# Sums of squares for the B/C norm in the attention pairs: one four-quadrant matmul group per two pairs, two buffers of squares, and a standard-deviation tile of its own

A Trainium2 kernel in raw Bass, reviewed for correctness before it was run.

## The reference

~~~python
import numpy as np
import jax
import jax.numpy as jnp
def _softmax(x, axis=-1):
    return jax.nn.softmax(x, axis=axis)
def _gelu(x):
    return jax.nn.gelu(x, approximate=True)
def _silu(x):
    return jax.nn.silu(x)
def _sigmoid(x):
    return jax.nn.sigmoid(x)
def _layernorm(x, axis=-1, eps=1e-05):
    m = jnp.mean(x, axis=axis, keepdims=True)
    v = jnp.var(x, axis=axis, keepdims=True)
    return (x - m) / jnp.sqrt(v + eps)
def _scatter_add(tgt, idx, src, axis=0):
    return tgt.at[idx].add(src)
def _segment_sum(src, seg, n):
    return jax.ops.segment_sum(src, seg, n)
kernel_name = 'mk_macaron_d1_jaxref_r8_a5039a'
def setup_inputs(seed: int=0):
    np.random.seed(seed)
    _w = jnp.asarray
    def _L0_attn_setup():
        import jax, jax.numpy as jnp
        import numpy as np
        EPS = 1e-06
        def rmsnorm(x, w):
            return x * jax.lax.rsqrt(jnp.mean(x * x, axis=-1, keepdims=True) + EPS) * w
        def rope(x, freqs):
            xr = x.reshape(x.shape[:-1] + (-1, 2))
            c, s = (jnp.cos(freqs), jnp.sin(freqs))
            x0, x1 = (xr[..., 0], xr[..., 1])
            return jnp.stack([x0 * c - x1 * s, x0 * s + x1 * c], axis=-1).reshape(x.shape)
        B_, L, D = (2, 256, 256)
        Din, H, P, N = (512, 64, 64, 128)
        key = jax.random.key(seed)
        ks = jax.random.split(key, 10)
        sd = lambda fan: 1.0 / np.sqrt(fan)
        f32 = jnp.float32
        return {'x': jax.random.normal(ks[0], (B_, L, D), f32), 'Wx': (jax.random.normal(ks[1], (Din, D)) * sd(D)).astype(f32), 'Wz': (jax.random.normal(ks[2], (Din, D)) * sd(D)).astype(f32), 'WB': (jax.random.normal(ks[3], (H * N, D)) * sd(D)).astype(f32), 'WC': (jax.random.normal(ks[4], (H * N, D)) * sd(D)).astype(f32), 'Wdt': jax.random.uniform(ks[5], (H, D), f32, -0.0001, 0.0001), 'Wlam': (jax.random.normal(ks[6], (H, D)) * sd(D)).astype(f32), 'Wth': (jax.random.normal(ks[7], (H * (N // 2), D)) * sd(D)).astype(f32), 'A_log': jnp.log(jnp.linspace(1.0, N, H)).astype(f32), 'Bn_w': jnp.ones((N,), f32), 'Cn_w': jnp.ones((N,), f32), 'B_bias': jnp.ones((H, N), f32), 'C_bias': jnp.ones((H, N), f32), 'Wout': (jax.random.normal(ks[8], (D, Din)) * sd(Din)).astype(f32)}
    _L0_attn_in = _L0_attn_setup()
    def _L0_ffn_setup():
        import jax, jax.numpy as jnp
        import numpy as np
        TOP_K = 8
        key = jax.random.key(seed)
        ks = jax.random.split(key, 5)
        B, S, H, I, E = (1, 256, 256, 96, 64)
        scale = 0.02
        return {'hidden_states': jax.random.normal(ks[0], (B, S, H), jnp.float32), 'Wr': jax.random.normal(ks[1], (E, H), jnp.float32) * scale, 'Wg': jax.random.normal(ks[2], (E, H, I), jnp.float32) * scale, 'Wu': jax.random.normal(ks[3], (E, H, I), jnp.float32) * scale, 'Wd': jax.random.normal(ks[4], (E, I, H), jnp.float32) * scale}
    _L0_ffn_in = _L0_ffn_setup()
    _d = {'L0_attn_x': _L0_attn_in['x'], 'L0_attn_Wx': _L0_attn_in['Wx'], 'L0_attn_Wz': _L0_attn_in['Wz'], 'L0_attn_WB': _L0_attn_in['WB'], 'L0_attn_WC': _L0_attn_in['WC'], 'L0_attn_Wdt': _L0_attn_in['Wdt'], 'L0_attn_Wlam': _L0_attn_in['Wlam'], 'L0_attn_Wth': _L0_attn_in['Wth'], 'L0_attn_A_log': _L0_attn_in['A_log'], 'L0_attn_Bn_w': _L0_attn_in['Bn_w'], 'L0_attn_Cn_w': _L0_attn_in['Cn_w'], 'L0_attn_B_bias': _L0_attn_in['B_bias'], 'L0_attn_C_bias': _L0_attn_in['C_bias'], 'L0_attn_Wout': _L0_attn_in['Wout'], 'L0_ffn_Wr': _L0_ffn_in['Wr'], 'L0_ffn_Wg': _L0_ffn_in['Wg'], 'L0_ffn_Wu': _L0_ffn_in['Wu'], 'L0_ffn_Wd': _L0_ffn_in['Wd']}
    _x0 = _d['L0_attn_x']
    _d['L0_attn_x'] = jax.random.normal(jax.random.fold_in(jax.random.key(seed), 1), (4, 512, 256), dtype=_x0.dtype)
    del _x0
    return _d
def reference(L0_attn_x, L0_attn_Wx, L0_attn_Wz, L0_attn_WB, L0_attn_WC, L0_attn_Wdt, L0_attn_Wlam, L0_attn_Wth, L0_attn_A_log, L0_attn_Bn_w, L0_attn_Cn_w, L0_attn_B_bias, L0_attn_C_bias, L0_attn_Wout, L0_ffn_Wr, L0_ffn_Wg, L0_ffn_Wu, L0_ffn_Wd):
    def _L0_attn_ref(x, Wx, Wz, WB, WC, Wdt, Wlam, Wth, A_log, Bn_w, Cn_w, B_bias, C_bias, Wout):
        import jax, jax.numpy as jnp
        import numpy as np
        EPS = 1e-06
        def rmsnorm(x, w):
            return x * jax.lax.rsqrt(jnp.mean(x * x, axis=-1, keepdims=True) + EPS) * w
        def rope(x, freqs):
            xr = x.reshape(x.shape[:-1] + (-1, 2))
            c, s = (jnp.cos(freqs), jnp.sin(freqs))
            x0, x1 = (xr[..., 0], xr[..., 1])
            return jnp.stack([x0 * c - x1 * s, x0 * s + x1 * c], axis=-1).reshape(x.shape)
        B_, L, D = x.shape
        H = A_log.shape[0]
        N = B_bias.shape[1]
        Din = Wx.shape[0]
        P = Din // H
        xp = x @ Wx.T
        z = x @ Wz.T
        Bm = (x @ WB.T).reshape(B_, L, H, N)
        Cm = (x @ WC.T).reshape(B_, L, H, N)
        Bm = rmsnorm(Bm, Bn_w) + B_bias
        Cm = rmsnorm(Cm, Cn_w) + C_bias
        dt = jax.nn.softplus(x @ Wdt.T)
        lam = jax.nn.sigmoid(x @ Wlam.T)
        theta = (x @ Wth.T).reshape(B_, L, H, N // 2)
        theta_cumsum = jnp.cumsum(theta * dt[..., None], axis=1)
        Bm = rope(Bm, theta_cumsum)
        Cm = rope(Cm, theta_cumsum)
        xh = xp.reshape(B_, L, H, P)
        A = -jnp.exp(A_log)
        alpha = jnp.exp(dt * A)
        beta = (1.0 - lam) * dt * alpha
        gamma = lam * dt
        def step(carry, inputs):
            h, B_prev, x_prev = carry
            Bt, Ct, xt, at, bt, gt = inputs
            h = at[..., None, None] * h + jnp.einsum('bh,bhn,bhp->bhnp', bt, B_prev, x_prev) + jnp.einsum('bh,bhn,bhp->bhnp', gt, Bt, xt)
            yt = jnp.einsum('bhn,bhnp->bhp', Ct, h)
            return ((h, Bt, xt), yt)
        h0 = jnp.zeros((B_, H, N, P), x.dtype)
        carry0 = (h0, jnp.zeros((B_, H, N), x.dtype), jnp.zeros((B_, H, P), x.dtype))
        seq = (Bm.transpose(1, 0, 2, 3), Cm.transpose(1, 0, 2, 3), xh.transpose(1, 0, 2, 3), alpha.transpose(1, 0, 2), beta.transpose(1, 0, 2), gamma.transpose(1, 0, 2))
        _, ys = jax.lax.scan(step, carry0, seq)
        y = ys.transpose(1, 0, 2, 3).reshape(B_, L, H * P)
        y = y * jax.nn.silu(z)
        return y @ Wout.T
    def _L0_ffn_ref(hidden_states, Wr, Wg, Wu, Wd):
        import jax, jax.numpy as jnp
        import numpy as np
        TOP_K = 8
        B, S, H = hidden_states.shape
        E = Wr.shape[0]
        T = B * S
        x = hidden_states.reshape(T, H)
        logits = jnp.einsum('th,eh->te', x, Wr)
        probs = jax.nn.softmax(logits.astype(jnp.float32), axis=-1)
        w, idx = jax.lax.top_k(probs, TOP_K)
        w = w / jnp.sum(w, axis=-1, keepdims=True)
        w = w.astype(x.dtype)
        combine = jnp.zeros((T, E), x.dtype).at[jnp.arange(T)[:, None], idx].add(w)
        gate = jnp.einsum('th,ehi->eti', x, Wg)
        up = jnp.einsum('th,ehi->eti', x, Wu)
        h = jax.nn.silu(gate) * up
        out = jnp.einsum('eti,eih,te->th', h, Wd, combine)
        return out.reshape(B, S, H)
    x = L0_attn_x
    x = x + 0.5 * _L0_ffn_ref(_layernorm(x, axis=-1), L0_ffn_Wr, L0_ffn_Wg, L0_ffn_Wu, L0_ffn_Wd)
    x = x + _L0_attn_ref(_layernorm(x, axis=-1), L0_attn_Wx, L0_attn_Wz, L0_attn_WB, L0_attn_WC, L0_attn_Wdt, L0_attn_Wlam, L0_attn_Wth, L0_attn_A_log, L0_attn_Bn_w, L0_attn_Cn_w, L0_attn_B_bias, L0_attn_C_bias, L0_attn_Wout)
    x = x + 0.5 * _L0_ffn_ref(_layernorm(x, axis=-1), L0_ffn_Wr, L0_ffn_Wg, L0_ffn_Wu, L0_ffn_Wd)
    return x
_drawn_inputs = setup_inputs
def setup_inputs(seed=0):
    import zlib
    import numpy as np
    out = dict(_drawn_inputs(seed))
    spreads = {'L0_attn_Bn_w': (1.0, 0.6),
     'L0_attn_Cn_w': (1.0, 0.6),
     'L0_attn_B_bias': (1.0, 0.2),
     'L0_attn_C_bias': (1.0, 0.2)}
    factors = {'L0_attn_Wdt': 64.0,
     'L0_attn_Wth': 3.48,
     'L0_ffn_Wr': 8.0,
     'L0_ffn_Wg': 8.0,
     'L0_ffn_Wu': 8.0,
     'L0_ffn_Wd': 8.0}
    for name, (base, spread) in spreads.items():
        noise = np.random.default_rng([zlib.crc32(name.encode()), seed]).standard_normal(out[name].shape)
        drawn = base * np.exp(spread * noise) if base else spread * noise
        out[name] = jnp.asarray(drawn.astype(out[name].dtype))
    for name, factor in factors.items():
        out[name] = (out[name] * factor).astype(out[name].dtype)
    return out
~~~

## The kernel before

This version passed the check below.

Parts that the change does not touch are left out, as marked.

~~~python
from contextlib import ExitStack, nullcontext
import numpy as np
import concourse.bass as bass
from concourse import mybir
F32 = mybir.dt.float32
F32R = mybir.dt.float32r
I32, U32 = mybir.dt.int32, mybir.dt.uint32
ALU = mybir.AluOpType
ACT = mybir.ActivationFunctionType
AX_X = mybir.AxisListType.X
P = 128
BATCH, SEQ, D = 4, 512, 256
SG = 2
KD = D // P
NE, NI, TOPK = 64, 96, 8
TT = SEQ // P
RT = SG * TT
NH2 = BATCH // SG
NRB = 2 * NE
LB = NRB + NE
HEAD = NE // 2
RING = 4
NXG, NWD, NYS = 3, 5, 3
AHEAD, BACK, LAST = 2, 2, 4
NI2 = 2 * NI
SLOTS = LB * P
NH, HP, NS = 64, 8, 128
NP = NH // 2
CL = 64
NC = SEQ // CL
DIN = NH * HP
KI = DIN // P
UN = 4
PW = 2 * HP
ENDW = 2 * HP * NC
ROWW = 2 * SEQ + ENDW
BCW, THW = 4 * KD * P, KD * P
ATW = BCW + THW
EPS_LN, EPS_NORM = 1e-5, 1e-6
MAGIC = 12582912.0
TWO_PI = 6.283185
class Signal:
    def __init__(self, every, ctx, nc, name, ahead=0, unit=1):
        self.sem, self.first, self.unit = ctx.enter_context(nc.semaphore(name)), 1 + ahead, unit
        every.append(self)
    def at(self, n):
        return n * self.unit + self.first
def split_matmul(e, dst, pairs, start, stop):
    n, c, ins = len(pairs) * 3, 0, None
    for (ah, al), (mh, ml) in pairs:
        for a, m in ((ah, mh), (al, mh), (ah, ml)):
            ins = e.matmul(dst, a, m, start=start and c == 0, stop=stop and c == n - 1,
                           skip_group_check=not (start and stop))
            c += 1
    return ins
def build(nc, x_in, w_gu, w_down, w_router, w_att, w_x, w_z, w_dtl, w_dth, a_log, w_out, bias_in, norm_w_in,
          rank_in, ident_in, cst_in, out):
    with ExitStack() as ctx:
        signals = []
        def ev(name, ahead=0):
            return Signal(signals, ctx, nc, name, ahead)
        def arr(name):
            return Signal(signals, ctx, nc, name, unit=16)
        def soft(name):
            return Signal(signals, ctx, nc, name, ahead=-1, unit=16)
        def sb_in(c):
            return lambda name, shape, dt=F32: c.enter_context(nc.sbuf_tensor(name, shape, dt))
        psum = lambda name, shape: ctx.enter_context(nc.psum_tensor(name, shape, F32))
# ... lines 69 to 76 left out
        std, rstd = sb("std", [P, TT]), sb("rstd", [P, TT])
        eps_ln, eps_nm, magic, half_pi = (sb(n, [P, 1]) for n in ("eps_ln", "eps_nm", "magic", "half_pi"))
        mean_w = sb("mean_w", [P, P])
        ident = sb("ident", [P, P])
        wr_sb = sb("wr_sb", [P, KD, NE])
        CST = {}
        at_col = 0
        for n, w in (("shift_mask", SEQ), ("diag_mask", CL), ("last_row", 1), ("head_mask", 4),
                     ("chunk_mask", 2), ("one_hot", 62)):
            CST[n] = (at_col, w)
            at_col += w
        cst = sb("cst", [P, at_col])
        constant = lambda n: cst[:, CST[n][0]:CST[n][0] + CST[n][1]]
        one_hot = constant("one_hot")
        before, every = sb("before", [P, P], F32R), sb("every", [P, P], F32R)
        col = sb("col", [P, 2])
# ... lines 93 to 116 left out
            wd = [sb(f"wd{i}", [NI, D]) for i in range(NWD)]
            xgT = [sb(f"xgT{i}", [P, KD, P]) for i in range(3)]
            sg, hh = ([sb(f"{n}{i}", [P, NI]) for i in range(2)] for n in ("sg", "hh"))
            hT = [sb(f"hT{i}", [NI, P]) for i in range(2)]
            ys = [sb(f"ys{i}", [P, 4, D]) for i in range(NYS)]
            with ExitStack() as route_ctx:
                sb = sb_in(route_ctx)
                xn1, xc1, sq1 = (sb(n, [P, KD, SEQ]) for n in ("xn1", "xc1", "sq1"))
                lg, ex, rest = (sb(n, [P, RT, NE]) for n in ("lg", "ex", "rest"))
                comb = rest
                chosen = sb("chosen", [P, RT, NE], F32R)
            rows_of = lambda a: [a[:, i, j * D:(j + 1) * D] for i in range(KD) for j in range(SEQ // D)]
            flat = lambda a: a[:, :, :].rearrange("p t n -> p (t n)")
            yk = [[a[:, k, :] for k in range(TOPK)] for a in xt] + [
                rows_of(xc) + rows_of(sq), rows_of(xc1) + rows_of(sq1)]
            acc = rows_of(xn1) + [flat(a)[:, i * D:(i + 1) * D] for a in (lg, ex) for i in range(2)]
        xd, yd = (nc.dram_tensor(n, [SLOTS, D], F32, kind="Internal").ap() for n in ("xd", "yd"))
        watt_dram = nc.dram_tensor("watt_dram", [NP, P, 2, ATW], F32R, kind="Internal").ap().bitcast(F32)
        attn_ctx = ctx
        sb = sb_in(attn_ctx)
        xbc = [sb(f"xbc{i}", [P, 4, SEQ]) for i in range(4)]
        rot = [sb(f"rot{i}", [P, 4, SEQ]) for i in range(2)]
        tmp = sb("tmp", [P, 4, SEQ])
        ths, nfr = (sb(n, [P, SEQ]) for n in ("ths", "nfr"))
        sq4 = sb("sq4", [P, 4, SEQ])
        btr = sb("btr", [P, 2, SEQ])
        x1 = sb("x1", [P, NH, TT, HP])
        rho = sb("rho", [P, NH, TT])
        x1p = [sb(f"x1p{i}", [P, P]) for i in range(4)]
        xwp = [sb(f"xwp{i}", [P, P]) for i in range(2)]
        st_in = bank[7][:, 0:ENDW]
        st = sb("st", [P, 32 * NC])
        ysb = sb("ysb", [P, TT, DIN])
        decay_t = sb("decay_t", [P, NC, NP, 2])
        dt_bc, al_bc = ([sb(f"{n}{i}", [P, SEQ]) for i in range(2)] for n in ("dt_bc", "al_bc"))
        end_bc = [sb(f"end_bc{i}", [P, ENDW]) for i in range(4)]
        rr_bc = [sb(f"rr_bc{i}", [P, 4, SEQ]) for i in range(2)]
        wb, th = ([sb(f"{n}{i}", [P, 2, w], F32R) for i in range(2)] for n, w in (("wb", BCW), ("th", THW)))
        wb_raw, th_raw = keep[:, 0:4, :].rearrange("p t d -> p (t d)"), sb("th_raw", [P, D])
        stage = [sb("stage0", [P, D]), th_raw]
        wx_sb = xbc[3][:, 0:KD, :]
        wz_sb = xbc[0][:, 0:KD, :]
        wo_sb = xbc[0][:, KD:, :].rearrange("p a b -> p (a b)").rearrange("p (f m) -> p f m", f=KI)
        wdtl_sb = xbc[2][:, 0, 0:KD * 2 * NH].rearrange("p (k n) -> p k n", k=KD)
        wdth_sb = xbc[2][:, 1, 0:KD * NH].rearrange("p (k n) -> p k n", k=KD)
        neg_a = sb("neg_a", [NH, 1])
        bias = sb("bias", [P, NP, 4])
        norm_w = sb("norm_w", [P, 4])
        stdr = decay_t[0:36, :, :, :].rearrange("p k q a -> p (k q a)")
        NORM_ROWS = slice(28, 36)
        rc_in, rc = sb("rc_in", [P, 32]), sb("rc", [P, 32])
        dks = [xc[:, i, :] for i in range(2)]
        m1, own = sq[:, 0, :], sq[:, 1, :]
        cinv = sq[:, 0, 0:TT * NH].rearrange("p (t n) -> p t n", t=TT)
        one, cum = sb("one", [P, 1]), sb("cum", [P, SEQ])
        ones = one[:, :].to_broadcast([P, SEQ])
        ytmp = cum[0:CL, 0:SEQ // 2]
        afr = ths
        dth = rot[0][0:NH, 0, :]
        alpha = rot[0][0:NH, 1, :]
        alpha0 = rot[0][0:NH, 2, :]
        dect = rot[0][0:NH, 3, :]
        hrow = rot[1][0:NH, 0:3, :].rearrange("p a b -> p (a b)")[:, 0:ROWW]
        dtk = tmp[:, 0, :].rearrange("p (s t n) -> p s t n", s=2, t=TT)
        lamk = tmp[:, 1, :].rearrange("p (s t n) -> p s t n", s=2, t=TT)
        gam = tmp[:, 2, 0:TT * NH].rearrange("p (t n) -> p t n", t=TT)
        oml = tmp[:, 2, TT * NH:].rearrange("p (t n) -> p t n", t=TT)
        dlt = tmp[:, 3, 0:TT * NH].rearrange("p (t n) -> p t n", t=TT)
        coef = tmp[:, 3, TT * NH:].rearrange("p (t n) -> p t n", t=TT)
        silu_z = [sq4[:, f, :] for f in range(KI)]
        gated = rot[1]
        row_dram = nc.dram_tensor("row_dram", [NP, 2, ROWW], F32, kind="Internal").ap()
        rr_dram = [nc.dram_tensor(f"rr_dram{i}", [8, SEQ], F32, kind="Internal").ap() for i in range(2)]
        a_const, a_x = arr("a_const"), arr("a_x")
        a_wgu, a_out = arr("a_wgu"), arr("a_out")
        a_yz = arr("a_yz")
        a_zf, a_sc = [arr(f"a_zf{i}") for i in range(NH2)], soft("a_sc")
        a_sp = [soft(f"a_sp{i}") for i in range(2)]
        a_xg, a_wd, a_ys = ([arr(f"{n}{i}") for i in range(c)] for n, c in (("a_xg", NXG), ("a_wd", NWD), ("a_ys", NYS)))
        a_yk = [soft(f"a_yk{i}") for i in range(2 * RING)]
        e_init, e_phase = ev("e_init"), ev("e_phase")
        e_mean, e_xc, e_sq, e_var, e_std, e_rstd, e_xn, e_xh, e_xl = (
            ev(n) for n in "e_mean e_xc e_sq e_var e_std e_rstd e_xn e_xh e_xl".split())
        e_lg, e_sub, e_ex, e_chain, e_mask, e_rank, e_tc, e_row = (
            ev(n) for n in "e_lg e_sub e_ex e_chain e_mask e_rank e_tc e_row".split())
        e_idx, e_owner, e_w8, e_xtT, e_xt = (ev(n) for n in "e_idx e_owner e_w8 e_xtT e_xt".split())
        e_xgT, e_xe, e_gu, e_sl, e_hh, e_hTm, e_hT, e_dn, e_ys = (
            ev(n) for n in "e_xgT e_xe e_gu e_sl e_hh e_hTm e_hT e_dn e_ys".split())
        e_cm, e_aT = ev("e_cm"), ev("e_aT")
        e_xo = ev("e_xo")
        def unread(e, dst, n):
            for _ in range(n):
                e.matmul(dst.rearrange("p (t n) -> p t n", n=P), before[:, :], every[:, :].unsqueeze(1).to_broadcast([P, TT, P]), start=True, stop=True)
        def end_phase(e, n, turning=0):
# ... lines 211 to 214 left out
        def stream(s):
            if isinstance(s, int):
                return lambda k: xs[:, s, k, :]
            return lambda k: xs[:, bass.ds(s, 1), k, :].rearrange("p a t -> p (a t)")
        e_rb = ev("e_rb")
        LN_TILES = [(xc, sq, xn, xh, xl, std, rstd, bank[2], bank[3]),
# ... lines 221 to 258 left out
        def layernorm_act(e, r, streams, b=None):
            runs = [(r + i, x) + LN_TILES[i] for i, x in enumerate(streams)]
            for r, x, xc, sq, xn, h, l, std, rstd, mb, vb in runs:
                e.wait_ge(e_xc.sem, e_xc.at(r + 1))
                e.activation(sq[:, :, :], xc[:, :, :], ACT.Square).then_inc(e_sq.sem, 1)
            for r, x, xc, sq, xn, h, l, std, rstd, mb, vb in runs:
                e.wait_ge(e_var.sem, e_var.at(r + 1))
                e.activation(std[:, :], vb[:, 0:TT], ACT.Sqrt, bias=eps_ln[:, 0:1]).then_inc(e_std.sem, 1)
            for r, x, xc, sq, xn, h, l, std, rstd, mb, vb in runs if b is not None else ():
                for k in range(KD):
                    e.wait_ge(e_xn.sem, e_xn.at(KD * r + k + 1))
                    e.activation(h[:, k, :], xn[:, k, 0:SEQ], ACT.Copy).then_inc(e_xh.sem, 1)
        CHAIN = 50
# ... lines 272 to 275 left out
        half_streams = lambda h: [stream(h * SG + s) for s in range(SG)]
        per_half = lambda a, h, n: a[:, h * n:h * n + n] if isinstance(h, int) else a[:, bass.ds(h * n, n)]
        def route_pe(e, g, h, r):
            e.wait_ge(e_xt.sem, e_xt.at(4 * g))
# ... lines 280 to 296 left out
            e.wait_ge(e_mask.sem, e_mask.at(g + 1))
            e.matmul(rkb[:, :], before[:, :], chosen[:, :, :].rearrange("p t n -> p (t n)"), start=True, stop=False, skip_group_check=True)
            for t in range(RT - 1):
                n = RT - 1 - t
                e.matmul(rkb[:, (t + 1) * NE:].rearrange("p (t n) -> p t n", n=NE), every[:, :],
                         chosen[:, t, :].unsqueeze(1).to_broadcast([P, n, NE]), start=False, stop=t == RT - 2, skip_group_check=True)
            for t in range(RT):
                ins = e.matmul(cntb, every[:, :], chosen[:, t, :], start=t == 0, stop=t == RT - 1)
# ... lines 305 to 430 left out
        GI = {0: 0, 2: 1, 3: 2}
# ... lines 432 to 487 left out
        START, LATE = 110, 10
# ... lines 489 to 492 left out
        def blocks_pe(e, c):
            B = c * LB
# ... lines 495 to 547 left out
        def blocks_act(e, c):
            B = c * LB
# ... lines 550 to 574 left out
        def blocks_dve(e, c):
            B = c * LB
# ... lines 577 to 602 left out
        def blocks_sp(e, c):
            B = c * LB
# ... lines 605 to 621 left out
            def load_down(n, v):
                if B + n >= NWD:
                    e.wait_ge(e_dn.sem, e_dn.at(B + n - NWD + 1))
                e.dma_start(wd[(B + n) % NWD][:, :], w_down[v] if isinstance(v, int) else w_down[bass.ds(v, 1), :, :].rearrange("a i d -> (a i) d")).then_inc(a_wd[(B + n) % NWD].sem, 16)
            def store_y(q):
                r = B // 4 + q
# ... lines 628 to 697 left out
        GR = 16
# ... lines 699 to 708 left out
        def gather_prep_pool(e, b):
            for i in range(NP):
# ... lines 711 to 715 left out
                if b > 0 and i == GR // 2:
                    e.wait_ge(e_yT.sem, e_yT.at(KI * b))
                    e.nop(nofuse=True)
                if i >= GR and i % 4 == 0:
# ... lines 720 to 784 left out
        W = [bank[4], bank[5], bank[6], bank[7]]
        XBANK = [bank[0], bank[1]]
        SSB, YB = bank[2], bank[3]
# ... lines 788 to 829 left out
        def prep_act(e, b):
# ... lines 831 to 843 left out
            e.activation(hm(sp_e), hm(sp_e), ACT.Exp, scale=-1.0)
            e.activation(tm(sp_e), tm(sp_e), ACT.Exp, scale=-1.0).then_inc(e_pc.sem, 1)
            e.activation(neg_a[:, :], neg_a[:, :], ACT.Exp).then_inc(e_pc.sem, 1)
            A_act(e, b * NP, 0, [1])
            e.wait_ge(e_pc.sem, e_pc.at(6 * b + 3))
            e.activation(neg_a[:, :], neg_a[:, :], ACT.Copy, scale=-1.0).then_inc(e_pc.sem, 1)
            e.wait_ge(e_pu.sem, e_pu.at(b + 1))
            e.activation(hm(sp_l), hm(sp_u), ACT.Ln)
# ... lines 852 to 854 left out
            e.wait_ge(e_p6.sem, e_p6.at(b + 1))
            e.activation(alpha, dth, ACT.Exp, scale=neg_a[:, 0:1]).then_inc(e_pc.sem, 1)
            A_act(e, b * NP + 1, 1, [0, 1])
            A_act(e, b * NP + 1, 1, [2, 3])
            R_act(e, b * (NP // 2))
            e.wait_ge(e_p5.sem, e_p5.at(b + 1))
            src = W[2][CL:P, :].rearrange("p (k a q) -> p k q a", k=NC, a=2)
            e.activation(decay_t[CL:P, :, :, :], src, ACT.Copy).then_inc(e_p3.sem, 1)
            if is_first(b):
                wb_high_act(e, 2, 0, 1)
        PREP_STEPS = 12
# ... lines 866 to 981 left out
        def attn_load_sp(e, b):
            wb_load_sp(e, b, 0, 0)
            th_load_sp(e, b, 0, 0)
            for dst, src in ((wx_sb, w_x), (wdtl_sb, w_dtl), (wdth_sb, w_dth),
                             (bias, bias_in), (norm_w, norm_w_in), (neg_a, a_log)):
                e.dma_start(dst[:], src).then_inc(a_aw.sem, 16)
            if is_first(b):
# ... lines 989 to 1004 left out
        def prep_sp(e, b):
            e.wait_ge(e_p4.sem, e_p4.at(b + 1))
            e.nop(nofuse=True)
            for a in range(2):
                r = slice(a * NP, (a + 1) * NP)
                e.dma_start(row_dram[:, a, 0:SEQ], hrow[r, 0:SEQ]).then_inc(a_roww.sem, 16)
                e.dma_start(row_dram[:, a, 2 * SEQ:ROWW], hrow[r, 2 * SEQ:ROWW]).then_inc(a_roww.sem, 16)
# ... lines 1012 to 1026 left out
        def row_sp(e, dst, q, cols, sem):
            for a in range(2):
                src = row_dram[q] if isinstance(q, int) else row_dram[bass.ds(q, 1)].rearrange("a r w -> (a r) w")
                half = slice(CL * a, CL * a + CL)
                e.dma_start(dst[half, :], src[a:a + 1, cols].to_broadcast([CL, cols.stop - cols.start])).then_inc(sem, 16)
        def dt_sp(e, q, j):
            row_sp(e, dt_bc[j % 2], q, slice(0, SEQ), a_dt[j % 2].sem)
        def al_sp(e, q, j):
            row_sp(e, al_bc[j % 2], q, slice(SEQ, 2 * SEQ), a_al[j % 2].sem)
        def end_sp(e, q, j):
            row_sp(e, end_bc[j % 4], q, slice(2 * SEQ, ROWW), a_end[j % 4].sem)
        def T_pe(e, m, j, cnt):
            if cnt is None:
# ... lines 1040 to 1056 left out
        def T_act2(e, m, j):
            e.wait_ge(e_cum.sem, e_cum.at(m + 1))
            e.wait_ge(e_nfr.sem, e_nfr.at(m))
            e.activation(W[2][:, :], cum[:, :], ACT.Identity, bias=magic[:, 0:1]).then_inc(e_rnd.sem, 1)
        def T_act3(e, m, j):
            e.wait_ge(e_nfr.sem, e_nfr.at(m + 1))
            e.activation(afr[:, :], nfr[:, :], ACT.Abs).then_inc(e_afr.sem, 1)
            e.wait_ge(e_t.sem, e_t.at(2 * m))
            e.activation(cs_sn[:, 1, :], nfr[:, :], ACT.Sin, scale=-TWO_PI)
            e.wait_ge(e_afr.sem, e_afr.at(m + 1))
            e.activation(cs_sn[:, 0, :], afr[:, :], ACT.Sin, scale=-TWO_PI, bias=half_pi[:, 0:1]).then_inc(e_cs.sem, 1)
        by_turns = lambda i: XBANK[i % 2]
        behind_transposes = lambda i: XBANK[i % 2]
        def A_pe(e, m, j, cnt, parts=range(4), of=by_turns):
            if parts[0] == 0 and cnt is None:
                e.wait_ge(e_wbs.sem, e_wbs.at(m + 1))
            elif parts[0] == 0:
                e.wait_ge(a_wb[j % 2].sem, a_wb[j % 2].at(cnt))
            for i in parts:
                if of is by_turns:
                    e.wait_ge(e_X.sem, e_X.at(4 * m + i - 1))
                elif i < 2:
                    e.wait_ge(e_bt.sem, e_bt.at(2 * (m - 4) + 1 + i))
                else:
                    e.wait_ge(e_X.sem, e_X.at(4 * m + i - 1))
                split_matmul(e, of(i)[:, :], [(pair_w(wb[j % 2], i, k), xpair[k]) for k in range(KD)],
                             True, True).then_inc(e_pj.sem, 1)
        def ss_pe(e, m, j):
            if j % 2 == 0:
                e.wait_ge(e_sr.sem, e_sr.at(m // 2 if isinstance(m, int) else m >> 1))
            e.wait_ge(e_X.sem, e_X.at(4 * (m + 1)))
            for eo in range(2):
                for ty in range(2):
                    first = 30 - 28 * (1 - ty) - 2 * (j % 2)
                    ins = e.matmul(SSB[32 * ty:32 * ty + 32, :], one_hot[:, first:first + 32], sq4[:, 2 * ty + eo, :],
                                   start=j % 2 == 0 and eo == 0, stop=j % 2 == 1 and eo == 1, skip_group_check=True)
            ins.then_inc(e_ssm.sem, 1)
        def A_act(e, m, j, parts=range(4), of=by_turns):
            if parts[0] == 0:
                e.wait_ge(e_t.sem, e_t.at(2 * (m - 3)))
            for i in parts:
                e.wait_ge(e_pj.sem, e_pj.at(4 * m + i + 1))
                e.activation(xbc[j % 4][:, i, :], of(i)[:, :], ACT.Copy, scale=norm_w[:, i:i + 1])
                e.wait_ge(e_ssm.sem, e_ssm.at(m))
                e.activation(sq4[:, i, :], of(i)[:, :], ACT.Square).then_inc(e_X.sem, 1)
        def R_act(e, gm):
            e.wait_ge(e_ssm.sem, e_ssm.at(2 * (gm + 1)))
            e.wait_ge(a_r1.sem, a_r1.at(gm))
            e.activation(stdr, SSB[0:36, :], ACT.Sqrt, scale=1.0 / NS, bias=eps_nm[0:36, 0:1]).then_inc(e_sr.sem, 1)
        def R_dve(e, gm):
            e.wait_ge(a_r1.sem, a_r1.at(gm + 1))
            e.wait_ge(a_r2.sem, a_r2.at(gm))
            e.reciprocal(rc[:, :], rc_in[:, :]).then_inc(e_rc.sem, 1)
        e_rc = ev("e_rc")
        def R_sp1(e, gm):
            e.wait_ge(e_sr.sem, e_sr.at(gm + 1))
            e.nop(nofuse=True)
            e.wait_ge(e_rc.sem, e_rc.at(gm))
            e.nop(nofuse=True)
            e.dma_start(rc_in[:, :], stdr[NORM_ROWS, :].rearrange("r (c w) -> r c w", w=32)).then_inc(a_r1.sem, 16)
        def R_sp2(e, gm, par):
            e.wait_ge(e_rc.sem, e_rc.at(gm + 1))
            e.nop(nofuse=True)
            e.dma_start(rr_dram[par].rearrange("r (c w) -> (r c) w", w=32), rc[:, :]).then_inc(a_r2.sem, 16)
        def R_sp3(e, gm, par):
            e.wait_ge(a_r2.sem, a_r2.at(gm + 1))
            e.nop(nofuse=True)
            e.wait_ge(e_xcc.sem, e_xcc.at(2 * (gm - 1)))
            e.nop(nofuse=True)
            for a in range(2):
                src = rr_dram[par].rearrange("(g a) t -> a g t", a=2)[a:a + 1]
                e.dma_start(rr_bc[par][CL * a:CL * a + CL, :, :], src.to_broadcast([CL, 4, SEQ])).then_inc(a_rr[par].sem, 16)
        def F_dve1(e, n, j, cnt):
            e.wait_ge(e_X.sem, e_X.at(4 * (n + 1)))
            par = (j // 2) % 2
            if j % 2 == 0:
                e.wait_ge(a_rr[par].sem, a_rr[par].at(2 * cnt))
            for ty, dst in ((0, e_xb), (1, e_xcc)):
                r = rr_bc[par][:, 2 * ty + j % 2, :]
                both = xbc[j][:, 2 * ty:2 * ty + 2, :]
                e.tensor_tensor(both, both, r.unsqueeze(1).to_broadcast([P, 2, SEQ]), ALU.mult).then_inc(dst.sem, 1)
        def F_dve2(e, n, j, cnt):
            p2, dk = j % 2, dks[j % 2]
            e.wait_ge(a_al[j % 2].sem, a_al[j % 2].at(2 * cnt))
# ... lines 1141 to 1148 left out
        def F_dve3(e, n, j, q, types):
# ... lines 1150 to 1154 left out
            X, R = xbc[j], rot[j % 2]
            for ty in types:
                bias_of = lambda i: bias[:, bass.ds(q, 1) if not isinstance(q, int) else slice(q, q + 1), i:i + 1].rearrange("p a c -> p (a c)")
                for o, i in ((R, 2 * ty), (tmp, 2 * ty + 1)):
                    ins = e.scalar_tensor_tensor(o[:, 2 * ty:2 * ty + 2, :], X[:, i, :].unsqueeze(1).to_broadcast([P, 2, SEQ]),
                                                 bias_of(i), cs_sn[:, :, :], ALU.add, ALU.mult)
                ins.then_inc(e_t.sem, 1)
        def F_pool(e, n, j, types):
            R = rot[j % 2]
            for ty in types:
                e.wait_ge(e_t.sem, e_t.at(2 * n + ty + 1))
                e.tensor_tensor(R[:, 2 * ty, :], R[:, 2 * ty, :], tmp[:, 2 * ty + 1, :], ALU.subtract)
                ins = e.tensor_tensor(R[:, 2 * ty + 1, :], R[:, 2 * ty + 1, :], tmp[:, 2 * ty, :], ALU.add)
            if ty == 1:
                ins.then_inc(e_R.sem, 1)
        e_own, e_Dp = ev("e_own"), ev("e_Dp")
        def own_pool(e, n, q):
            blocks = lambda a: a.rearrange("p (c w) -> p c w", w=CL)
            r = rho[:, bass.ds(2 * q, 2) if not isinstance(q, int) else slice(2 * q, 2 * q + 2), :].rearrange("p a t -> p (a t)")
            e.wait_ge(e_Dp.sem, e_Dp.at(n))
            e.nop(nofuse=True)
# ... lines 1176 to 1180 left out
        def XP_act(e, n, j, q):
            e.wait_ge(e_Y.sem, e_Y.at(n - 3))
            for dst, src in ((x1p, x1),):
                v = src[:, bass.ds(2 * q, 2) if not isinstance(q, int) else slice(2 * q, 2 * q + 2), :, :]
                for k in range(2):
                    o = dst[j % 4][:, :].rearrange("p (c k d) -> p c k d", c=2 * TT, k=2)[:, :, k, :]
                    in_chunk = constant("chunk_mask")[:, k:k + 1]
                    ins = e.activation(o, v.rearrange("p a t d -> p (a t) d"), ACT.Copy, scale=in_chunk)
            ins.then_inc(e_xp.sem, 1)
        G_of = [W[3][:, 0:SEQ // 2], YB[:, SEQ // 2:]]
        def G_pe(e, p, j):
            R = rot[j % 2]
# ... lines 1193 to 1196 left out
            for t in range(TT):
                for eo in range(2):
                    for a in range(2):
                        h = slice(CL * a, CL * a + CL)
                        for k in (2 * t, 2 * t + 1):
                            o = G_of[a][CL * (k % 2):CL * (k % 2) + CL, CL * t:CL * t + CL]
                            ins = e.matmul(o, R[h, eo, CL * k:CL * k + CL], R[h, 2 + eo, CL * k:CL * k + CL],
                                           start=eo == 0, stop=eo == 1)
            ins.then_inc(e_G.sem, 1)
        def tr_pe(e, p, j, eo, x):
            if eo == 0:
                e.wait_ge(e_R.sem, e_R.at(p + 1))
            e.wait_ge(e_bt.sem, e_bt.at(2 * p + (eo if x == 0 else 0)))
            for t in range(TT):
                ins = e.transpose(XBANK[x][:, t * P:(t + 1) * P], rot[j % 2][:, eo, t * P:(t + 1) * P], ident[:, :])
            ins.then_inc(e_bte.sem, 1)
        def K_act(e, p, j, eo, x):
            e.wait_ge(e_bte.sem, e_bte.at(2 * p + eo + 1))
            e.wait_ge(e_S.sem, e_S.at(p))
            e.activation(btr[:, eo, :], XBANK[x][:, :], ACT.Copy).then_inc(e_bt.sem, 1)
        def K_dve1(e, p, j):
            e.wait_ge(e_G.sem, e_G.at(p + 1))
# ... lines 1219 to 1221 left out
            for a in range(2):
                c = slice(a * SEQ // 2, (a + 1) * SEQ // 2)
                ins = e.tensor_tensor(m1[:, c], G_of[a], dk[:, c], ALU.mult)
            ins.then_inc(e_M.sem, 1)
        def K2_pe(e, p, j):
# ... lines 1227 to 1230 left out
            S = st_in.rearrange("p (o d k) -> p o k d", o=2, d=HP)
            for t in range(TT):
                nk = 2 if t < TT - 1 else 1
                for eo in range(2):
                    for a in range(2):
                        h = slice(CL * a, CL * a + CL)
                        i = xw[:, a, t, :].rearrange("p (k d) -> p k d", k=2)[:, 0:nk, :]
                        ins = e.matmul(S[h, eo, 2 * t + 1:2 * t + 1 + nk, :], btr[:, eo, t * P + CL * a:t * P + CL * a + CL], i, start=True, stop=True)
            ins.then_inc(e_S.sem, 1)
        def K_dve2(e, p, j, cnt):
# ... lines 1241 to 1243 left out
            for a in range(2):
                h = slice(CL * a, CL * a + CL)
                ins = e.tensor_tensor_scan(st[h, ENDW * a:ENDW * a + ENDW], end_bc[j % 4][h, :], st_in[h, :], 0.0, ALU.mult, ALU.add)
            ins.then_inc(e_H.sem, 1)
        def Y_pe(e, p, j, yev):
# ... lines 1249 to 1254 left out
            for i in range(2 * (NC - 1)):
                k, eo = 1 + i // 2, i % 2
                if i < 2 * TT:
                    a, t = i // TT, i % TT
                    o = y[0:CL, 2 * t:2 * t + 2, w + HP * a:w + HP * a + HP]
                    e.matmul(o, m1[:, (a * TT + t) * CL:(a * TT + t + 1) * CL], c4(x1p[j][:, :])[:, a * TT + t],
                             start=True, stop=True)
                ins = e.matmul(y[CL:P, k, w:w + PW].rearrange("p (a d) -> p a d", a=2), R[:, 2 + eo, CL * k:CL * k + CL], hist[:, eo, :, :, k], start=eo == 0, stop=eo == 1)
            ins.then_inc(e_Y.sem, 1)
        def Y_dve(e, p, q2, n, nfr_done):
# ... lines 1265 to 1278 left out
        def in_turn(j, first, last):
            T = not (last and j == UN - 1)
            A = not last or j == 0
            SS = not last or j <= 1
            RG = j % 2 == 1 and not (last and j == 3)
            K = not (first and j == 0)
            return T, A, SS, RG, K
        def turn_pe(e, b, it, first, last):
            N, Q, NB = b * NP + it * UN, it * UN, NP // UN
            for j in range(UN):
                n, q, p, jp = N + j, Q + j, N + j - 1, (j - 1) % UN
                T, A, SS, RG, K = in_turn(j, first, last)
                ac = None if is_first(b) else (b - 1) * (NP // 2) + it * 2 + (j + 3) // 2 + 1
                tc = None if is_first(b) else (b - 1) * (NP // 2) + it * 2 + (j + 2) // 2 + 1
                Y = not (first and j < 2)
# ... lines 1294 to 1308 left out
                if last and j == 1:
                    e.wait_ge(e_sr.sem, e_sr.at((b + 1) * (NP // 2)))
                    e.nop(nofuse=True)
                if last and j >= 1:
# ... lines 1313 to 1319 left out
        def turn_act(e, b, it, first, last):
            N, Q, NB = b * NP + it * UN, it * UN, NP // UN
            for j in range(UN):
                n, q, p, jp = N + j, Q + j, N + j - 1, (j - 1) % UN
                T, A, SS, RG, K = in_turn(j, first, last)
# ... lines 1325 to 1353 left out
        def turn_pool(e, b, it, first, last):
            N, Q, NB = b * NP + it * UN, it * UN, NP // UN
            for j in range(UN):
                n, q, p, jp = N + j, Q + j, N + j - 1, (j - 1) % UN
                T, A, SS, RG, K = in_turn(j, first, last)
# ... lines 1359 to 1368 left out
        def turn_dve(e, b, it, first, last):
            N, Q, NB = b * NP + it * UN, it * UN, NP // UN
            for j in range(UN):
                n, q, p, jp = N + j, Q + j, N + j - 1, (j - 1) % UN
                T, A, SS, RG, K = in_turn(j, first, last)
# ... lines 1374 to 1388 left out
                if RG:
                    R_dve(e, gm + 1)
                F_dve3(e, n, j, q, [0])
                F_dve3(e, n, j, q, [1])
                if K:
                    K_dve2(e, p, jp, b * NB + it + (j > 0))
        def turn_sp(e, b, it, first, last):
            N, Q, NB = b * NP + it * UN, it * UN, NP // UN
            for j in range(UN):
                n, q, p, jp = N + j, Q + j, N + j - 1, (j - 1) % UN
                T, A, SS, RG, K = in_turn(j, first, last)
                gm = b * (NP // 2) + it * 2 + j // 2
                if is_first(b) and not last:
                    wb_load_sp(e, b, q + 4, j)
# ... lines 1403 to 1422 left out
                if RG:
                    R_sp1(e, gm + 1)
                if not (last and j >= 2):
                    e.wait_ge(e_D.sem, e_D.at(n + 1))
                    e.nop(nofuse=True)
                    al_sp(e, q + 2, j + 2)
                if RG:
                    R_sp2(e, gm + 1, (j // 2 + 1) % 2)
                    R_sp3(e, gm + 1, (j // 2 + 1) % 2)
        def pairs_pe(e, b):
            N, NB, G = b * NP, NP // UN, b * (NP // 2)
# ... lines 1434 to 1445 left out
            tr_pe(e, p, j, 1, 0)
            unread(e, SSB[:, :], 2)
            K2_pe(e, p, j)
            z_pe(e, b, 3)
            Y_pe(e, p, j, 0)
        def pairs_act(e, b):
            N, NB, G = b * NP, NP // UN, b * (NP // 2)
# ... lines 1453 to 1470 left out
        def pairs_pool(e, b):
            N, NB, G = b * NP, NP // UN, b * (NP // 2)
# ... lines 1473 to 1481 left out
        def pairs_dve(e, b):
            N, NB, G = b * NP, NP // UN, b * (NP // 2)
# ... lines 1484 to 1499 left out
        def pairs_sp(e, b):
            N, NB, G = b * NP, NP // UN, b * (NP // 2)
            e.wait_ge(e_th.sem, e_th.at(N + 1))
            e.nop(nofuse=True)
            th_load_sp(e, b, 2, 0)
            turn_sp(e, b, 0, True, False)
            with e.Fori(1, NB - 1) as it:
                turn_sp(e, b, it, False, False)
            turn_sp(e, b, NB - 1, False, True)
            e.wait_ge(e_t.sem, e_t.at(2 * (N + NP - 3)))
            e.nop(nofuse=True)
            e.dma_start(wz_sb, w_z).then_inc(a_tw.sem, 16)
            e.dma_start(wo_sb, w_out).then_inc(a_tw.sem, 16)
            if is_first(b):
                for i in range(2):
                    e.wait_ge(a_wst[i].sem, a_wst[i].at(NP // 2))
                    e.wait_ge(a_tst[i].sem, a_tst[i].at(NP // 2))
        def z_pe(e, b, f):
            e.wait_ge(a_tw.sem, a_tw.at(2 * (b + 1)))
            if f == 0:
                e.wait_ge(e_X.sem, e_X.at(4 * (b + 1) * NP))
            else:
                e.wait_ge(e_sz.sem, e_sz.at(KI * b + f))
            for k in range(KD):
                ins = e.matmul(XBANK[1][:, :], wz_sb[:, k, f * P:(f + 1) * P], xn[:, k, 0:SEQ], start=k == 0, stop=k == KD - 1)
            ins.then_inc(e_z.sem, 1)
        def z_act(e, b, f):
            e.wait_ge(e_ssm.sem, e_ssm.at((b + 1) * NP))
            e.wait_ge(e_z.sem, e_z.at(KI * b + f + 1))
            e.activation(silu_z[f], XBANK[1][:, :], ACT.Silu).then_inc(e_sz.sem, 1)
        def tail_pe(e, b):
            e.wait_ge(e_sz.sem, e_sz.at(KI * (b + 1)))
            unread(e, SSB[:, :], 6)
            e.wait_ge(e_yev.sem, e_yev.at((b + 1) * (NP // 2)))
            for f in range(KI):
                for t in range(TT):
                    ins = e.transpose(bank[f][:, t * P:(t + 1) * P], ysb[:, t, f * P:(f + 1) * P], ident[:, :])
                ins.then_inc(e_yT.sem, 1)
            if gathers(b):
                tokens_pe(e, b)
            unread(e, bank[5][:, :], 5)
            e.wait_ge(e_gt.sem, e_gt.at(KI * (b + 1)))
            for m in range(KD):
                for f in range(KI):
                    ins = e.matmul(bank[4 + m][:, :], wo_sb[:, f, m * P:(m + 1) * P], gated[:, f, :], start=f == 0, stop=f == KI - 1)
                ins.then_inc(e_o.sem, 1)
        def tail_dve(e, b, s):
            e.wait_ge(e_Y.sem, e_Y.at((b + 1) * NP))
            for f in range(KI):
                e.wait_ge(e_sz.sem, e_sz.at(KI * b + f + 1))
                e.wait_ge(e_yT.sem, e_yT.at(KI * b + f + 1))
                e.tensor_tensor(gated[:, f, :], silu_z[f], bank[f][:, :], ALU.mult).then_inc(e_gt.sem, 1)
            if gathers(b):
                tokens_dve(e, b)
# ... lines 1554 to 1556 left out
        NCONST = 4
        LNF = NH2 * SG
# ... lines 1559 to 1610 left out
        def _(e):
            start_signals(e, 2)
            e.memset(mean_w[:, :], 1.0 / D)
            e.memset(xn[:, :, SEQ:], 0.0)
            e.memset(eps_nm[:, :], EPS_NORM)
            e.memset(magic[:, :], MAGIC)
            e.memset(half_pi[:, :], float(np.pi / 2))
# ... lines 1618 to 1680 left out
def arrays_of(a):
# ... lines 1682 to 1684 left out
    rank = np.concatenate([p[:, None] < p[None], np.ones((P, P)), p[:, None], np.ones((P, 1))], axis=1).astype(np.float32)
    def tiles(w, eo):
        w = w.reshape(NP, 2, -1, eo, D).transpose(0, 3, 4, 1, 2).reshape(NP, eo, KD, P, P)
        return w.transpose(0, 3, 1, 2, 4)
# ... lines 1689 to 1692 left out
    nw = np.concatenate([np.tile(a[w].reshape(NS // 2, 2), (2, 1)) for w in ("L0_attn_Bn_w", "L0_attn_Cn_w")], axis=1)
# ... lines 1694 to 1698 left out
    head = p[:, None] // CL == np.tile(np.arange(2), 2)[None]
# ... lines 1700 to 1722 left out
def kernel(**inputs):
# ... lines 1724 to 1727 left out
    args = [nc.dram_tensor(n, v.shape, mybir.dt.from_np(v.dtype), kind="ExternalInput").ap() for n, v in arrays.items()]
    out = nc.dram_tensor("out_x", (BATCH, P, KD, SEQ), F32, kind="ExternalOutput").ap()
# ... lines 1730 to 1734 left out
~~~

## The change

The change gathers the norm statistics of two consecutive head pairs and computes them in one go on the odd pair. Eight 32-column matmuls fill all four partition quadrants of `SSB`, where before each pair issued its own four into two quadrants. To keep both pairs' squares alive, `sq4` becomes two tiles indexed by pair parity. `stdr` moves out of `decay_t` into its own full-height tile, and the eight useful rows leave through two DMAs. The counts on `e_ssm` and `a_r1` are rescaled to one increment and two increments per group.

~~~diff
--- before.py
+++ after.py
@@ -137,9 +137,10 @@
         xbc = [sb(f"xbc{i}", [P, 4, SEQ]) for i in range(4)]
         rot = [sb(f"rot{i}", [P, 4, SEQ]) for i in range(2)]
         tmp = sb("tmp", [P, 4, SEQ])
         ths, nfr = (sb(n, [P, SEQ]) for n in ("ths", "nfr"))
-        sq4 = sb("sq4", [P, 4, SEQ])
+        sq4 = [sb(f"sq4_{i}", [P, 4, SEQ]) for i in range(2)]
+        stdr = sb("stdr", [P, SEQ])
         btr = sb("btr", [P, 2, SEQ])
         x1 = sb("x1", [P, NH, TT, HP])
         rho = sb("rho", [P, NH, TT])
         x1p = [sb(f"x1p{i}", [P, P]) for i in range(4)]
@@ -161,10 +162,8 @@
         wdth_sb = xbc[2][:, 1, 0:KD * NH].rearrange("p (k n) -> p k n", k=KD)
         neg_a = sb("neg_a", [NH, 1])
         bias = sb("bias", [P, NP, 4])
         norm_w = sb("norm_w", [P, 4])
-        stdr = decay_t[0:36, :, :, :].rearrange("p k q a -> p (k q a)")
-        NORM_ROWS = slice(28, 36)
         rc_in, rc = sb("rc_in", [P, 32]), sb("rc", [P, 32])
         dks = [xc[:, i, :] for i in range(2)]
         m1, own = sq[:, 0, :], sq[:, 1, :]
         cinv = sq[:, 0, 0:TT * NH].rearrange("p (t n) -> p t n", t=TT)
@@ -182,9 +181,9 @@
         gam = tmp[:, 2, 0:TT * NH].rearrange("p (t n) -> p t n", t=TT)
         oml = tmp[:, 2, TT * NH:].rearrange("p (t n) -> p t n", t=TT)
         dlt = tmp[:, 3, 0:TT * NH].rearrange("p (t n) -> p t n", t=TT)
         coef = tmp[:, 3, TT * NH:].rearrange("p (t n) -> p t n", t=TT)
-        silu_z = [sq4[:, f, :] for f in range(KI)]
+        silu_z = [sq4[0][:, f, :] for f in range(KI)]
         gated = rot[1]
         row_dram = nc.dram_tensor("row_dram", [NP, 2, ROWW], F32, kind="Internal").ap()
         rr_dram = [nc.dram_tensor(f"rr_dram{i}", [8, SEQ], F32, kind="Internal").ap() for i in range(2)]
         a_const, a_x = arr("a_const"), arr("a_x")
@@ -1080,41 +1079,44 @@
                 else:
                     e.wait_ge(e_X.sem, e_X.at(4 * m + i - 1))
                 split_matmul(e, of(i)[:, :], [(pair_w(wb[j % 2], i, k), xpair[k]) for k in range(KD)],
                              True, True).then_inc(e_pj.sem, 1)
+        half = lambda m: m // 2 if isinstance(m, int) else m >> 1
         def ss_pe(e, m, j):
             if j % 2 == 0:
-                e.wait_ge(e_sr.sem, e_sr.at(m // 2 if isinstance(m, int) else m >> 1))
+                return
+            e.wait_ge(e_sr.sem, e_sr.at(half(m)))
             e.wait_ge(e_X.sem, e_X.at(4 * (m + 1)))
             for eo in range(2):
-                for ty in range(2):
-                    first = 30 - 28 * (1 - ty) - 2 * (j % 2)
-                    ins = e.matmul(SSB[32 * ty:32 * ty + 32, :], one_hot[:, first:first + 32], sq4[:, 2 * ty + eo, :],
-                                   start=j % 2 == 0 and eo == 0, stop=j % 2 == 1 and eo == 1, skip_group_check=True)
+                for g in range(4):
+                    first = 30 * (g % 2)
+                    ins = e.matmul(SSB[32 * g:32 * g + 32, :], one_hot[:, first:first + 32], sq4[g % 2][:, 2 * (g // 2) + eo, :],
+                                   start=eo == 0, stop=eo == 1, skip_group_check=True)
             ins.then_inc(e_ssm.sem, 1)
         def A_act(e, m, j, parts=range(4), of=by_turns):
             if parts[0] == 0:
                 e.wait_ge(e_t.sem, e_t.at(2 * (m - 3)))
             for i in parts:
                 e.wait_ge(e_pj.sem, e_pj.at(4 * m + i + 1))
                 e.activation(xbc[j % 4][:, i, :], of(i)[:, :], ACT.Copy, scale=norm_w[:, i:i + 1])
-                e.wait_ge(e_ssm.sem, e_ssm.at(m))
-                e.activation(sq4[:, i, :], of(i)[:, :], ACT.Square).then_inc(e_X.sem, 1)
+                e.wait_ge(e_ssm.sem, e_ssm.at(half(m)))
+                e.activation(sq4[j % 2][:, i, :], of(i)[:, :], ACT.Square).then_inc(e_X.sem, 1)
         def R_act(e, gm):
-            e.wait_ge(e_ssm.sem, e_ssm.at(2 * (gm + 1)))
-            e.wait_ge(a_r1.sem, a_r1.at(gm))
-            e.activation(stdr, SSB[0:36, :], ACT.Sqrt, scale=1.0 / NS, bias=eps_nm[0:36, 0:1]).then_inc(e_sr.sem, 1)
+            e.wait_ge(e_ssm.sem, e_ssm.at(gm + 1))
+            e.wait_ge(a_r1.sem, a_r1.at(2 * gm))
+            e.activation(stdr[:, :], SSB[:, :], ACT.Sqrt, scale=1.0 / NS, bias=eps_nm[:, 0:1]).then_inc(e_sr.sem, 1)
         def R_dve(e, gm):
-            e.wait_ge(a_r1.sem, a_r1.at(gm + 1))
+            e.wait_ge(a_r1.sem, a_r1.at(2 * (gm + 1)))
             e.wait_ge(a_r2.sem, a_r2.at(gm))
             e.reciprocal(rc[:, :], rc_in[:, :]).then_inc(e_rc.sem, 1)
         e_rc = ev("e_rc")
         def R_sp1(e, gm):
             e.wait_ge(e_sr.sem, e_sr.at(gm + 1))
             e.nop(nofuse=True)
             e.wait_ge(e_rc.sem, e_rc.at(gm))
             e.nop(nofuse=True)
-            e.dma_start(rc_in[:, :], stdr[NORM_ROWS, :].rearrange("r (c w) -> r c w", w=32)).then_inc(a_r1.sem, 16)
+            for h in range(2):
+                e.dma_start(rc_in[CL * h:CL * h + CL, :], stdr[CL * h + 30:CL * h + 34, :].rearrange("r (c w) -> r c w", w=32)).then_inc(a_r1.sem, 16)
         def R_sp2(e, gm, par):
             e.wait_ge(e_rc.sem, e_rc.at(gm + 1))
             e.nop(nofuse=True)
             e.dma_start(rr_dram[par].rearrange("r (c w) -> (r c) w", w=32), rc[:, :]).then_inc(a_r2.sem, 16)
@@ -1523,9 +1525,9 @@
             for k in range(KD):
                 ins = e.matmul(XBANK[1][:, :], wz_sb[:, k, f * P:(f + 1) * P], xn[:, k, 0:SEQ], start=k == 0, stop=k == KD - 1)
             ins.then_inc(e_z.sem, 1)
         def z_act(e, b, f):
-            e.wait_ge(e_ssm.sem, e_ssm.at((b + 1) * NP))
+            e.wait_ge(e_ssm.sem, e_ssm.at((b + 1) * (NP // 2)))
             e.wait_ge(e_z.sem, e_z.at(KI * b + f + 1))
             e.activation(silu_z[f], XBANK[1][:, :], ACT.Silu).then_inc(e_sz.sem, 1)
         def tail_pe(e, b):
             e.wait_ge(e_sz.sem, e_sz.at(KI * (b + 1)))
~~~

## The check

The check is the build for the chip, then a run in the instruction-level simulator with its race detector on. The run must end, and the outputs must be finite and agree with the reference within bounds. The ways it can end:

A. it passes
B. a data race: two accesses to the same memory (SBUF, PSUM or DRAM) that nothing orders, a PSUM bank conflict among them
C. a semaphore race: a wait that different increments can meet, or an increment or clear that is not ordered with a wait and can change what the wait sees
D. deadlock or hang: instructions wait on each other for ever, whether the build finds the cycle, the simulator stops, or the run times out
E. NaN or inf turns up in an output or on the way
F. wrong values: finite, but they differ from the reference by more than the check allows
G. a read of memory that was never written or still holds another tile's data, or an access out of bounds
H. the build refuses the kernel: no space, an operand or instruction that the hardware rules do not allow, or a check of the builder such as low-precision accumulation
I. the chip stops the program with an error

## The review, before the run

**Rows and layout: safe.** The old offsets 2, 0, 30 and 28, read against `NORM_ROWS = slice(28, 36)`, put the live columns of `one_hot` at 30 and 31. With `first = 30 * (g % 2)`, g=0 fills rows 30 and 31, g=1 rows 32 and 33, g=2 rows 94 and 95, g=3 rows 96 and 97. `stdr[CL * h + 30:CL * h + 34]` takes exactly these, in order g = 2·type + parity. That is what `rr_bc[par][:, 2 * ty + j % 2, :]` expects. Each DMA moves 4·512 = 64·32 elements.

**PSUM flags and uninitialised reads: safe.** Each g owns one quadrant, starts at eo=0 and stops at eo=1. The Trainium skill's PSUM page makes the cleared region bank × quadrant, so interleaving is harmless. Four M=32 outputs write all 128 partitions, so the whole-bank `Sqrt` reads nothing stale.

**`sq4` reuse: safe.** Pair m overwrites the squares of m−2, which group m//2 − 1 read. `e_ssm.at(half(m))` asks for exactly m//2 groups. `ss_pe` on the odd pair waits for `e_X.at(4 * (m + 1))`, which covers both tiles. `z_act` waits for `(b + 1) * (NP // 2)` before it writes `sq4[0]`.

**`stdr`, `rc_in`, `SSB`: safe.** `R_act` waits for `a_r1.at(2 * gm)` and `R_dve` for `a_r1.at(2 * (gm + 1))`. Both DMAs of the next group wait for `e_rc`, so no increment can stand in for another. `ss_pe` waits for `e_sr.at(half(m))` before it overwrites `SSB`. The visible waits only became weaker, so they add no cycle. A stale `e_ssm` count in unshown code would hang.

**Space.** The change adds 8 KiB and 2 KiB per partition. The attention tiles now come to about 156 KiB. Persistent tiles are only partly shown (`xs`, `xc`, `sq`, `xn`, `xh`, `xl`, `keep`, constants) and come to roughly 48 to 52 KiB. Against about 208 KiB usable, this is tight and cannot be closed from the text.

**Least trusted: the early `return` in `ss_pe`.** On even pairs it drops more than matmuls. It also drops PE's wait `e.wait_ge(e_X.sem, e_X.at(4 * (m + 1)))`, which told PE that ACT had finished reading `XBANK` for that pair.

The counts `ac` and `e_bt.at(2 * (m - 4) + 1 + i)` show that turn j projects pair n+3, behind the transposes of p = n−1. The statistics call in that turn is for n+2.

`tr_pe` writes `XBANK[x]`, but its own waits are `e_R.at(p + 1)` and `e_bt.at(2 * p + ...)`. The `e_bt` wait covers only `K_act(p-1)`. On ACT those copies come before `A_act(n+2)`, because `A_pe(n+2)` parts 0 and 1 wait for them. Parts 2 and 3 of pair n+2 were then put into banks 0 and 1 again. PE's waits for those parts, `e_X.at(4 * m + i - 1)`, prove only that parts 0 and 1 were read.

Take m = n+2 = 6. Before the change, `ss_pe(6)` made PE wait for 28 part completions before going on. Now the highest count PE has seen is `e_X.at(26)`, from part 3. Parts 2 and 3 may still be under `Copy` or `Square` when the transposes of pair 3 overwrite banks 0 and 1.

The path through `e_R` goes back to `F_dve3(p)` and `T_act3(p)`, which sit one ACT turn too early. A detour through DVE's rounding step and `T_act2(n)` would help only if ACT issues that after all of `A_act(n+2)`. The order inside `turn_act` and `turn_pe` is not shown. `A_pe` in the first turn, which has no transposes, may lean on the same lost wait.

Odd pairs keep the wait, so only every other turn is exposed. Such an overlap is an unordered PSUM write against a read, and also a bank conflict between PE and ACT.

Chances: A 35%, B 43%, C 2%, D 5%, E 1%, F 3%, G 2%, H 8%, I 1%.

Forecast: B.

## The result

The version failed with a data race.

~~~text
PsumBankConflict: PSUM bank conflict (core 0): PE WRITE(bank0) and the earlier Activation READ(bank0) both use PSUM bank 0, partitions 0-31, and nothing orders them: the earlier instruction is Activation instruction #648 and engine PE is only synchronized with Activation instructions through #646. Two engines may not access one 2048-byte PSUM bank within the same 32-partition quadrant at the same time, reads included and whether or not their bytes overlap (here partitions 0-127 on Activation and 0-127 on PE): the bank is one single-ported RAM per partition and the hardware does not arbitrate. On trn2 the NEFF runs to completion and NRT reports TRAINIUM_NC_ERROR_TYPE_PSUM_COLLISION (NRT_EXEC_COMPLETED_WITH_ERR, code 1004), a colliding read can return corrupted data and a colliding Activation or DVE write is mostly dropped; measured for every pairing of a PE write, an Activation read or write and a DVE read or write in one block, clean across quadrants and across banks. Order the two with a semaphore wait, or put them on different banks. (neuron-cc's scheduler fences such pairs, in a pass concourse does not run; Tile serializes the accesses to each PSUM bank.)
Prior Instruction I-17427 : ACT Activation wait:S[e_ssm]>=3 out=[dt.float32@sq4_0_set+1024:[[2048, 128], [1, 512]]] in=[dt.float32@bank0_set:[[512, 128], [1, 512]], 0, 1, 0] func=ActivationFunctionType.Square  update:S[e_X]++1
Current Instruction I-5051 :  PE Matmult wait:S[e_bt]>=4 out=[dt.float32@bank0_set:[[512, 128], [1, 512]]] in=[dt.float32r@xh_set:[[1024, 128], [1, 512]], dt.float32r@wb1_set:[[2048, 128], [1, 128]]] start_tensor_calc=True stop_tensor_calc=False tile_size=(128, 128) tile_position=(0, 0) 
~~~

## The repair

A later version passed the same check. Against the failing version:

~~~diff
--- before.py
+++ after.py
@@ -1076,22 +1076,23 @@
                     e.wait_ge(e_X.sem, e_X.at(4 * m + i - 1))
                 elif i < 2:
                     e.wait_ge(e_bt.sem, e_bt.at(2 * (m - 4) + 1 + i))
                 else:
                     e.wait_ge(e_X.sem, e_X.at(4 * m + i - 1))
                 split_matmul(e, of(i)[:, :], [(pair_w(wb[j % 2], i, k), xpair[k]) for k in range(KD)],
                              True, True).then_inc(e_pj.sem, 1)
         half = lambda m: m // 2 if isinstance(m, int) else m >> 1
         def ss_pe(e, m, j):
+            e.wait_ge(e_X.sem, e_X.at(4 * (m + 1)))
             if j % 2 == 0:
+                e.nop(nofuse=True)
                 return
             e.wait_ge(e_sr.sem, e_sr.at(half(m)))
-            e.wait_ge(e_X.sem, e_X.at(4 * (m + 1)))
             for eo in range(2):
                 for g in range(4):
                     first = 30 * (g % 2)
                     ins = e.matmul(SSB[32 * g:32 * g + 32, :], one_hot[:, first:first + 32], sq4[g % 2][:, 2 * (g // 2) + eo, :],
                                    start=eo == 0, stop=eo == 1, skip_group_check=True)
             ins.then_inc(e_ssm.sem, 1)
         def A_act(e, m, j, parts=range(4), of=by_turns):
             if parts[0] == 0:
                 e.wait_ge(e_t.sem, e_t.at(2 * (m - 3)))
~~~

## Why

The fault is the early exit in `ss_pe`. On an even pair the new code runs `if j % 2 == 0:` and `return` before it reaches `e.wait_ge(e_X.sem, e_X.at(4 * (m + 1)))`. The matmuls for that pair did move to the odd pair. The wait, however, also told PE that ACT had read all four projection parts of pair m out of `XBANK`, and that service went with it.

The message can be decoded from the code. `at(n)` is n + 1 for a signal that `ev` makes with its default `ahead`; the declarations of `e_ssm`, `e_bt` and `e_X` are not printed and give `ahead` 1, 4 and 2, so for these three it is n + 2, n + 5 and n + 3.

- **The ACT instruction.** It waits for `e_ssm` >= 3, so `half(m)` is 1 and m is 2 or 3. It writes `sq4_0`, so m is even: pair 2. The offset 1024 is 2 · 512, so i = 2, and `by_turns` and `behind_transposes` both put part 2 in bank 0.
- **The PE instruction.** It waits for `e_bt` >= 4 and writes bank 0 from `wb1`. `e_bt.at(2 * (m - 4) + 1 + i)` with i = 0 gives m = 3. This is the first matmul of pair 3, part 0.

Counted in `e_X`, the `Square` of pair 2, part 2 is part completion 8 + 3 = 11. The highest count that the shown projection waits demand of PE before pair 3 is for pair 2, part 3: `e_X.at(4 * m + i - 1)` = `e_X.at(10)`, which ends at the `Square` of part 1. `A_act` issues a `Copy` and a `Square` per part. The gap from #646 to #648 fits the `Copy` and `Square` of part 2.

In the version before the change, `ss_pe` for pair 2 waited for `e_X.at(12)`, which covers completion 11. In the failing version that call does nothing, and pair 3 may overwrite bank 0 while ACT still reads pair 2.

The wait on `e_bt` that pair 3 does carry concerns no copy out of the transposes: it asks for 4, and `e_bt` starts at 5. The message shows that it did not carry PE beyond #646. It is met from the start, before any `K_act`. The order inside `turn_act` and `turn_pe` is not printed, so it stays open whether a transpose could collide as well. The run stopped at the projection matmul.

The repair moves `e.wait_ge(e_X.sem, e_X.at(4 * (m + 1)))` above the test, so even pairs execute it again. `e.nop(nofuse=True)` gives the wait an instruction of its own, since the even path has no matmul to attach it to. The same idiom appears elsewhere in the kernel. Whether the wait would work without the nop was not run.

On odd pairs the wait only changes places with the one on `e_sr`; both still precede the matmuls.

This is a cure. `e_X` is raised by the `Square` itself, after the `Copy` of the same part, so the reads are finished before PE goes on. Count 12 also covers part 3 in bank 1.

The split `sq4`, the separate `stdr`, the four-quadrant matmuls, the two DMAs into `rc_in` and the rescaled `e_ssm` and `a_r1` counts are unchanged in the repaired version, which passes. They have nothing to do with the fault. The dropped wait on `e_sr` for even pairs was not restored either, and the check passes without it: `ss_pe` does not write `SSB` there.

## On a chip

It can do harm: the Trainium skill's PSUM page says a TensorE write meeting a ScalarE read in one bank and quadrant raises a collision error (status 1004), and the read mostly returns wrong data. Even without an overlap in one cycle, the code allows pair 3 to replace pair 2's projection before `Copy` or `Square` reads it. How often the two would meet in time on a chip is not shown.

## The review in hindsight

The review forecast B and named the cause. The deciding step was to ask what else the early `return` drops: "It also drops PE's wait" on `e_X`, which "told PE that ACT had finished reading `XBANK` for that pair". It also counted that PE then knows only parts 0 and 1, and saw that only even pairs are exposed.

One detail went differently. The review wrote that parts 2 and 3 "may still be under `Copy` or `Square` when the transposes of pair 3 overwrite banks 0 and 1". The run stopped instead at the projection matmul of the next pair, part 0 of pair 3, against part 2 of pair 2. The review described the projection as running "behind the transposes" and did not test whether its own `e_bt` wait covers the previous pair's parts 2 and 3. `A_pe` shows that parts 0 and 1 under `behind_transposes` have no `e_X` wait at all; the review named the projection as a suspect for the first turn, "which has no transposes", and that is where the run stopped. Which of the two comes first depends on lines not printed.

## What to carry to other kernels

When a step is skipped on some trips, list every wait inside it and ask which later instructions on that engine relied on it. A wait written in front of one buffer's reader may be the only thing that guards another buffer. For each PSUM bank, name the semaphore count that proves the last read finished before the next write, and recompute it for the skipped trips. If the work goes but the wait is still needed, keep the wait on an instruction of its own.
